# Transformer layer with attention, normalisation and an NF4-quantised gated feed-forward network

A Trainium2 kernel in raw Bass, and a series of changes to it. Each change is traced through the code, then its result is given.

The kernel projects 2048 tokens of width `E` = 512 to queries, keys and values in `NBK` = 4 blocks of 512. It then runs attention in half-blocks of 256 tokens, normalises, and applies a gated feed-forward network in `NS` steps. Beside this work, units of the feed-forward weights are loaded into two-slot `nf_w`, divided by block maxima kept in `nf_max`, rounded in `LEVELS` = 15 levels, one per NF4 bound, by the scalar and vector engines, scaled, and stored to `dq_d`. Each engine runs its own program, and semaphores raised on completion order every access across engines and DMA queues. The attention buffers, among them `v_bd_0` and `v_bd_1`, are allocated over the closed projection stack, so GpSimd clears these two only after waits on the last accesses to the projection buffers beneath them.

## The inputs

The reference program's inputs, by name, type and shape:

~~~text
L0_attn_hidden_states: float32 [4, 512, 512]
L0_attn_wq: float32 [512, 512]
L0_attn_bq: float32 [512]
L0_attn_wk: float32 [512, 512]
L0_attn_bk: float32 [512]
L0_attn_wv: float32 [512, 512]
L0_attn_bv: float32 [512]
L0_attn_wl: float32 [512, 512]
L0_attn_bl: float32 [512]
L0_ffn_w1: float32 [1376, 512]
L0_ffn_w2: float32 [1376, 512]
L0_ffn_w3: float32 [512, 1376]
~~~

## The kernel

This version passes the check below. Parts that the changes do not touch are left out, as marked.

~~~python
from contextlib import ExitStack
import numpy as np
import concourse.bass as bass
from concourse import mybir
F32 = mybir.dt.float32
F32R = mybir.dt.float32r
BF16 = mybir.dt.bfloat16
ALU = mybir.AluOpType
ACT = mybir.ActivationFunctionType
AX = mybir.AxisListType
P = 128
NF4 = np.array([-1.0, -0.6961928009986877, -0.5250730514526367, -0.39491748809814453,
                -0.28444138169288635, -0.18477343022823334, -0.09105003625154495, 0.0,
                0.07958029955625534, 0.16093020141124725, 0.24611230194568634,
                0.33791524171829224, 0.44070982933044434, 0.5626170039176941,
                0.7229568362236023, 1.0], dtype=np.float32)
BOUNDS = (NF4[:-1] + NF4[1:]) * np.float32(0.5)
LEVELS = len(BOUNDS)
QBLOCK = 64
EPS = 1e-5
TINY = 1.2e-38
STEEP = float(2.0 ** 64)
def level_bound(i):
    b = BOUNDS[i]
    return float(b if NF4[i + 1] > 0 else np.nextafter(b, np.float32(2.0), dtype=np.float32))
def layer_kernel(nc, x, wq, bq, wk, bk, wv, bv, w1, w2, w3, out):
    B, S, E = x.shape
    T = B * S
    KC = E // P
    H, D = 32, 16
    HID = w1.shape[0]
    NJ = -(-HID // P)
    HLAST = HID - (NJ - 1) * P
    Q4 = 4
    BK, TB = 512, 256
    NBK, NHB = T // BK, T // TB
    TI, GI = TB // Q4, 16
    NG = TI // GI
    GG = NHB * NG
    DV = D + 1
    MV = Q4 * DV
    Q_RUNS = ((0, 3), (0, 2), (0, 1))
    K_RUNS = ((0, 3), (1, 2), (2, 1))
    KS = D * 6
    TS = TB + 16
    GROUPS = [range(0, 4), range(4, 8), range(8, NJ)]
    NJG = 4
    STEPS = [(g, b, j) for g in range(len(GROUPS)) for b in range(NBK) for j in GROUPS[g]]
    NS = len(STEPS)
    BLOCK_OF = [g * NBK + b for g, b, _ in STEPS]
    LAST_STEP = [max(s for s in range(NS) if BLOCK_OF[s] == n) for n in range(3 * NBK)]
    FIRST_STEP = [min(s for s in range(NS) if BLOCK_OF[s] == n) for n in range(3 * NBK)]
    def rows_of(j):
        return HLAST if j == NJ - 1 else P
    UNITS = []
    for g, js in enumerate(GROUPS):
        UNITS += [("w", g, j) for j in js] + [("t", g, t) for t in range(2)]
    NU = len(UNITS)
    NU0 = len(GROUPS[0]) + 2
    def valid(g):
        return min(HID, P * (GROUPS[g][-1] + 1)) - P * GROUPS[g][0]
    def even_width(g):
        return -(-valid(g) // QBLOCK) * QBLOCK
    def odd_width(g):
        return -(-(valid(g) + QBLOCK // 2) // QBLOCK) * QBLOCK
    def width(u):
        kind, g, _ = UNITS[u]
        return 2 * E if kind == "w" else even_width(g) + odd_width(g)
    def parts_of(u):
        kind, _, j = UNITS[u]
        return rows_of(j) if kind == "w" else P
    WMAX = max(width(u) for u in range(NU))
    NBMAX = WMAX // QBLOCK
    NY = 3
    NQK, NV, NPV = 6, 4, 4
    TV = TI + 8
# ... lines 77 to 79 left out
    qk_d = nc.dram_tensor("qk_parts", [2, NHB, 3 * E, TS], BF16, kind="Internal").ap()
    v_d = nc.dram_tensor("v_blocks", [NHB, E, TB], F32, kind="Internal").ap()
    dq_d = nc.dram_tensor("dequantised", [NU, P, WMAX], F32, kind="Internal").ap()
    x1_d = nc.dram_tensor("x1_parts", [NBK, P, 2, KC, BK], F32, kind="Internal").ap()
    LV_P = [1, 1, 1, 1, 1, 1, 1, 1, 1, 2, 2, 2] * NBK
    LV_P[:4] = [0, 1, 1, 1]
    LV_A = [2] * GG
    for b in range(NBK - 1):
        LV_A[8 * b + 10:8 * b + 13] = [1, 1, 1]
    LV_F = [(2, 3)] * (8 * NJG) + [(0, 0)] * (NS - 8 * NJG)
    TURNS = [("w", 0, c) for c in range(KC)] + [("x", 0, c) for c in range(KC)]
# ... lines 91 to 95 left out
    HEADS = [range(0, 7), range(7, 14), range(14, 21), range(21, 28), range(28, 32)]
    CT_AT, XT_AT, MOMENTS_AT, NORM_AT, F_AT = {}, {}, {}, {}, {}
# ... lines 98 to 104 left out
    LATE = {8 * b + 8 + k: 8 * b + 13 for b in range(NBK - 1) for k in range(2)}
    CONTEXT_AT = {}
# ... lines 107 to 110 left out
    T_UNITS = [u for u in range(NU0) if UNITS[u][0] == "t"]
    W_UNITS = [u for u in range(NU0) if UNITS[u][0] == "w"]
# ... lines 113 to 116 left out
    F_TURNS = {0: [("xt", NBK - 1, 0), ("xt", NBK - 1, 1)], 1: [("xt", NBK - 1, 2), ("xt", NBK - 1, 3)]}
# ... lines 118 to 124 left out
    RELOAD_AT = {}
# ... lines 126 to 135 left out
    TURN = {key: n for n, key in enumerate(TURNS)}
    HIGH = {key: n for n, key in enumerate(k for k in TURNS if k[0] != "ct")}
    with ExitStack() as both, ExitStack() as proj, ExitStack() as att:
        def sb(name, shape, dt, stack=both):
            return stack.enter_context(nc.sbuf_tensor(name, shape, dt))
        def sem(name):
            return both.enter_context(nc.semaphore(name))
        def bank(name, n):
            return both.enter_context(nc.psum_tensor(name, [P, n, 512], F32))
        ident = sb("ident", [P, P], F32)
        bias = sb("bias", [P, 3, KC], F32)
        bound_b = sb("bound_b", [P, LEVELS], F32)
        half_neg = sb("half_neg", [P, Q4], F32)
        st6 = sb("st6", [P, Q4, 6], F32)
        mv = sb("mv", [P, Q4, 2], F32)
        ve = sb("ve", [P, Q4], F32)
        rstd = sb("rstd", [P, Q4], F32)
        nmr = sb("nmr", [P, Q4], F32)
        crec = sb("crec", [P, 2, 7 * Q4], F32)
        smax = sb("smax", [P, 2, GI], F32)
        nf_max = sb("nf_max", [P, 2, NBMAX], F32)
        nf_den = sb("nf_den", [P, NBMAX], F32)
        nf_rec = sb("nf_rec", [P, NBMAX], F32)
        part = sb("part", [P, T // P, E], F32)
        nf_w = sb("nf_w", [P, 2, WMAX], F32)
        nf_acc = sb("nf_acc", [P, WMAX], F32)
        nf_st = sb("nf_st", [P, WMAX], F32)
        nf_y = sb("nf_y", [P, NY, WMAX], F32)
        w_hl = [sb(f"w_hl{i}", [P, 2, KC, E], F32R, proj) for i in range(3)]
        x_hl = [sb(f"x_hl{i}", [P, 2, KC, BK], F32R, proj) for i in range(2)]
        qk_p = sb("qk_p", [P, NQK, 3, BK + TS - TB], BF16, proj)
        qk_r = sb("qk_r", [P, 3, BK], F32, proj)
        v_t = sb("v_t", [P, NV, BK], F32, proj)
        room = sb("room", [P, 2200], F32, proj)
        wst = sb("wst", [P, 2, KC, E], F32, proj)
        proj.close()
        st_0 = [sb(n, [KS, H, TS], BF16, att) for n in ("q_st0", "k_st0")]
        st_1 = [sb(n, [KS, H, TS], BF16, att) for n in ("q_st1", "k_st1")]
        stacks = (st_0, st_1)
        ctx = sb("ctx", [MV, H, P], F32, att)
        prob = sb("prob", [P, 2, GI, H], F32, att)
        probT = sb("probT", [P, 2, GI, H], F32, att)
        y_tmp = sb("y_tmp", [P, 7 * Q4 * D], F32, att)
        x1_st = sb("x1_st", [P, 2, 2, BK], F32R, att)
        v_bd_1 = sb("v_bd_1", [P, MV, TV], F32, att)
        v_bd_0 = sb("v_bd_0", [P, MV, TV], F32, att)
# ... lines 182 to 262 left out
        s_out = sem("s_out")
        def wait(eng, s, value):
            if value > 0:
                eng.wait_ge(s, value)
        def of_slot(n, slot, slots):
            return (n - slot + slots - 1) // slots
        def parts_stored(eng, tiles):
            for r in range(NQK):
                wait(eng, s_stq[r], 32 * of_slot(tiles, r, NQK))
        def values_stored(eng, tiles):
            for r in range(NV):
                wait(eng, s_stv[r], 16 * of_slot(tiles, r, NV))
        def x1_stored(eng, b):
            for r in range(2):
                eng.wait_ge(s_stx[r], 16 * 2 * (b + 1))
        def slot_of(i, part):
            return part if i == 0 else 2 - part
        def psum_free(eng, tau):
            b, k = divmod(tau, 3 * KC)
            if k < 2 * KC:
                eng.wait_ge(s_qr, 2 * KC * b + k + 1)
            else:
                eng.wait_ge(s_vev, KC * b + k - 2 * KC + 1)
        def down_over(eng, step):
            n = BLOCK_OF[step]
            if step == LAST_STEP[n]:
                eng.wait_ge(s_sum, Q4 * (n + 1))
            else:
                eng.wait_ge(s_down, step + 1 - n)
        def blocks(t):
            return t.rearrange("p (b k) -> p b k", k=QBLOCK)
        def turn_bank(key):
            return ps_t[:, TURN[key] % 2]
# ... lines 296 to 311 left out
        def cols(b, e=None):
            return slice(Q4 * b, Q4 * b + Q4)
        block = both.enter_context(nc.Block())
        @block.sync
        def _(sp):
            loaded = [0]
            def load_x(b):
                for e in range(2):
                    sp.dma_start(part[TI * e:TI * e + TI, cols(b)],
                                 xf[BK * b + TB * e:BK * b + TB * e + TB, :].rearrange("(q i) f -> i q f", q=Q4)
                                 ).then_inc(s_x[b], 16)
            def load_unit():
                u = loaded[0]
                if u == NU:
                    return
                loaded[0] += 1
                kind, g, k = UNITS[u]
                wait(sp, s_ny, LEVELS * (u - 1))
                if kind == "w":
                    for w in range(2):
                        sp.dma_start(nf_w[0:parts_of(u), u % 2, E * w:E * w + E],
                                     (w1, w2)[w][P * k:P * k + parts_of(u), :]).then_inc(s_nld[u % 2], 16)
                else:
                    rows = w3_pairs[P * k:P * k + P]
                    first, n, odd = P * GROUPS[g][0], even_width(g), odd_width(g)
                    sp.dma_start(nf_w[:, u % 2, 0:n], rows[:, first:first + n]).then_inc(s_nld[u % 2], 16)
                    first += HID - QBLOCK // 2
                    sp.dma_start(nf_w[:, u % 2, n:n + odd], rows[:, first:first + odd]).then_inc(s_nld[u % 2], 16)
            def levels(n, state=[0]):
                state[0] += n
                while loaded[0] < NU and state[0] >= LEVELS * (loaded[0] - 1):
                    load_unit()
            def store_unit(u):
                sp.wait_ge(s_dq, u + 1)
                sp.dma_start(dq_d[u, 0:parts_of(u), 0:width(u)], nf_st[0:parts_of(u), 0:width(u)]).then_inc(s_dst, 16)
            stored = [0]
            def store_units(slot):
                while stored[0] < NU and finished[stored[0]] < slot:
                    store_unit(stored[0])
                    stored[0] += 1
            def reload(u):
                kind, g, k = UNITS[u]
                sp.wait_ge(s_dst, 16 * (u + 1))
                if kind == "w":
                    at = P * (k - GROUPS[g][0])
                    for w in range(2):
                        sp.dma_start(f1[g % 2][1][0:parts_of(u), w, :, at:at + P].bitcast(F32),
                                     dq_d[u, 0:parts_of(u), E * w:E * w + E].rearrange("p (c k) -> p c k", c=KC)
                                     ).then_inc(s_rld[u], 16)
                else:
                    for r, first in enumerate((0, even_width(g) + QBLOCK // 2)):
# ... lines 363 to 366 left out
                        if valid(g) % P:
                            sp.dma_start(home[:, whole, 0:valid(g) % P],
                                         dq_d[u, :, first + P * whole:first + valid(g)]).then_inc(s_rld[u], 16)
            def load_stack(i, hb):
                stack, runs, s_ld = stacks[hb % 2][i], (Q_RUNS, K_RUNS)[i], (s_ldq, s_ldk)[i][hb % 2]
                row = 0
                for first, n in runs:
                    sp.dma_start(stack[row:row + D * n].rearrange("r h t -> r (h t)"),
                                 qk_d[i, hb, first * E:(first + n) * E].rearrange("(r h) t -> r (h t)", h=H)
                                 ).then_inc(s_ld, 16)
                    row += D * n
            def load_v(hb):
                for q in range(Q4):
                    sp.dma_start(v_bd[hb % 2][32 * q:32 * q + 32, DV * q:DV * q + D, 0:TI],
                                 v_d[hb].rearrange("(d t) s -> t d s", d=D)[:, :, TI * q:TI * q + TI]
                                 ).then_inc(s_ldv[hb % 2], 16)
# ... lines 383 to 392 left out
            for tau in range(3 * KC * NBK + 1):
                b, k = divmod(tau - 1, 3 * KC)
                if tau and k < 2 * KC:
# ... lines 396 to 398 left out
                    for e in range(2):
                        sp.dma_start(qk_d[i, 2 * b + e].rearrange("(a f) t -> f a t", a=3)[P * m:P * m + P],
                                     qk_p[:, n % NQK, :, TB * e:TB * e + TS]).then_inc(s_stq[n % NQK], 16)
                elif tau:
                    m = k - 2 * KC
                    n = KC * b + m
                    sp.wait_ge(s_vev, n + 1)
                    sp.dma_start(v_d[2 * b:2 * b + 2, P * m:P * m + P].rearrange("e f t -> f e t"),
                                 v_t[:, n % NV].rearrange("p (e t) -> p e t", e=2)).then_inc(s_stv[n % NV], 16)
                store_units(tau - len(LV_P) - len(LV_A))
                if tau < len(LV_P):
                    levels(LV_P[tau])
            sp.wait_ge(s_proj, 3 * KC * NBK - KC)
            parts_stored(sp, 2 * KC)
            load_stack(0, 0)
            sp.wait_ge(s_proj, 3 * KC * NBK)
            load_stack(1, 0)
            values_stored(sp, KC)
            sp.wait_ge(s_vzero, 1 + Q4)
            load_v(0)
            load_stack(0, 1)
            load_stack(1, 1)
            for G in range(GG):
                hb, g = divmod(G, NG)
                store_units(G - len(LV_A))
                levels(LV_A[G])
                if g == 1 and hb + 1 < NHB:
                    if hb:
                        sp.wait_ge(s_pv, NG * hb)
                    else:
                        sp.wait_ge(s_vzero, 2 + 2 * Q4)
                    values_stored(sp, KC * ((hb + 1) // 2 + 1))
                    load_v(hb + 1)
                if g == 3 and hb + 2 < NHB:
                    sp.wait_ge(s_score, NG * hb + NG)
                    parts_stored(sp, 2 * KC * ((hb + 2) // 2 + 1))
                    load_stack(0, hb + 2)
                    load_stack(1, hb + 2)
                if G == GG - NG:
                    sp.wait_ge(s_score, GG - NG)
                    for u in T_UNITS + W_UNITS:
                        reload(u)
                for key in XT_AT.get(G, []):
                    _, b, c = key
                    sp.wait_ge(s_tl, TURN[key] + 1)
                    sp.dma_start(x1_d[b, :, :, c], x1_st[:, c % 2].bitcast(F32)).then_inc(s_stx[c % 2], 16)
            def load_x1(n):
                if n == 0:
                    sp.wait_ge(s_score, GG)
                elif n == 1:
                    sp.wait_ge(s_tr, TURN[("ct", NBK - 1, len(HEADS) - 1)] + 1)
                else:
                    sp.wait_ge(s_up, LAST_STEP[n - 2] + 1)
                x1_stored(sp, n % NBK)
                sp.dma_start(x1_hl[n % 2][:].bitcast(F32), x1_d[n % NBK]).then_inc(s_ldx[n % 2], 16)
            def store_out(b, q):
                sp.wait_ge(s_o, Q4 * b + q + 1)
                for e in range(2):
                    t0 = BK * b + TB * e + TI * q
                    sp.dma_start(of[t0:t0 + TI, :], part[TI * e:TI * e + TI, Q4 * b + q]).then_inc(s_out, 16)
            load_x1(0)
            load_x1(1)
            for s in range(NS):
# ... lines 462 to 464 left out
                if s == 0:
                    sp.wait_ge(s_pv, GG)
                if s == NBK * NJG + 1:
                    sp.wait_ge(s_sum, Q4 * NBK)
                for u in RELOAD_AT.get(s, []):
                    reload(u)
                for key in F_TURNS.get(s, []):
                    if key[0] == "xt":
                        _, bb, c = key
                        sp.wait_ge(s_tl, TURN[key] + 1)
                        sp.dma_start(x1_d[bb, :, :, c], x1_st[:, c % 2].bitcast(F32)).then_inc(s_stx[c % 2], 16)
                n = BLOCK_OF[s]
# ... lines 477 to 482 left out
                store_out(NBK - 1, q)
            sp.wait_ge(s_out, 16 * 2 * Q4 * NBK)
        @block.gpsimd
        def _(pool):
            pool.memset(qk_p[:, :, :, BK:], 0.0).then_inc(s_pad, 1)
            pool.memset(ident[:], 0.0).then_inc(s_ident, 1)
            pool.wait_ge(s_ident, 1)
            pool.affine_select(out=ident[:], in_=ident[:], compare_op=ALU.not_equal, fill=1.0, base=0,
                               pattern=[[-1, P]], channel_multiplier=1).then_inc(s_ident, 1)
            for i in range(LEVELS):
                pool.memset(bound_b[:, i:i + 1], -level_bound(i) * STEEP).then_inc(s_const, 1)
            pool.memset(half_neg[:], -0.5).then_inc(s_const, 1)
            pool.wait_ge(s_tr, TURN[("w", 2, KC - 1)] + 1)
            for slot in range(2):
                if slot:
                    pool.wait_ge(s_vzero, 1 + Q4)
                    pool.wait_ge(s_ql, 2 * KC * NBK)
                    parts_stored(pool, 2 * KC * NBK)
                    values_stored(pool, KC * NBK)
                pool.memset(v_bd[slot][:], 0.0).then_inc(s_vzero, 1)
                pool.wait_ge(s_vzero, (1 + Q4) * slot + 1)
                for q in range(Q4):
                    pool.memset(v_bd[slot][32 * q:32 * q + 32, DV * q + D], 1.0).then_inc(s_vzero, 1)
            for b in range(NBK):
                pool.wait_ge(s_ve, b + 1)
                pool.wait_ge(s_const, LEVELS + 1)
                pool.tensor_tensor(rstd[:], ve[:], half_neg[:], ALU.pow).then_inc(s_rstd, 1)
            for n in range(Q4 * NBK):
                q = n % Q4
                pool.wait_ge(s_ve2, n + 1)
                wait(pool, s_o, n - Q4 + 1)
                pool.tensor_tensor(rstd[:, q:q + 1], ve[:, q:q + 1], half_neg[:, 0:1], ALU.pow).then_inc(s_rstd2, 1)
        @block.scalar
        def _(act):
            level = [0]
            def steep(n):
                for at in range(level[0], min(level[0] + n, LEVELS * NU)):
                    u, i = divmod(at, LEVELS)
                    p, w = parts_of(u), width(u)
                    if i == 0:
                        act.wait_ge(s_nnorm, u + 1)
                    wait(act, s_nacc, at - NY + 1)
                    act.activation(nf_y[0:p, at % NY, 0:w], nf_w[0:p, u % 2, 0:w], ACT.Identity,
                                   bias=bound_b[0:p, i:i + 1], scale=STEEP).then_inc(s_ny, 1)
                level[0] = min(level[0] + n, LEVELS * NU)
            def high(key):
                act.wait_ge(s_tr, TURN[key] + 1)
                kind, k, c = key
                if kind == "w":
# ... lines 532 to 536 left out
                elif kind == "xt":
                    wait(act, s_stx[c % 2], 16 * (2 * k + c // 2))
                    dst, src = x1_st[:, c % 2, 0], turn_bank(key)
                else:
# ... lines 541 to 543 left out
                    if g == 0:
                        act.wait_ge(s_score, GG)
                    elif g == 1:
                        x1_stored(act, NBK - 1)
# ... lines 548 to 550 left out
            def part_high(n):
                b, k = divmod(n, 2 * KC)
                i, m = divmod(k, KC)
                tau = 3 * KC * b + k
                act.wait_ge(s_proj, tau + 1)
                wait(act, s_stq[n % NQK], 32 * (n // NQK))
                act.activation(qk_p[:, n % NQK, slot_of(i, 0), 0:BK], ps_p[:, tau % 3], ACT.Identity,
                               bias=bias[:, i, m:m + 1]).then_inc(s_qh, 1)
            def part_middle(n):
                i = n % (2 * KC) // KC
                act.wait_ge(s_qr, n + 1)
                act.activation(qk_p[:, n % NQK, slot_of(i, 1), 0:BK], qk_r[:, n % 3], ACT.Copy).then_inc(s_qm, 1)
            def value(n):
                b, m = divmod(n, KC)
                tau = 3 * KC * b + 2 * KC + m
                act.wait_ge(s_proj, tau + 1)
                wait(act, s_stv[n % NV], 16 * (n // NV))
                act.activation(v_t[:, n % NV], ps_p[:, tau % 3], ACT.Identity, bias=bias[:, 2, m:m + 1]
                               ).then_inc(s_vev, 1)
            def exp(G):
                act.wait_ge(s_ssub, G + 1)
                act.activation(prob[:, G % 2], prob[:, G % 2], ACT.Exp, scale=1.0 / float(np.sqrt(np.float32(D)))
                               ).then_inc(s_exp, 1)
            def context(G):
                hb, g = divmod(G, NG)
                b, e = divmod(hb, 2)
                act.wait_ge(s_pv, G + 1)
                if e == 0 and g == 0 and b:
                    act.wait_ge(s_tr, TURN[("ct", b - 1, len(HEADS) - 1)] + 1)
                at = TI * e + GI * g
                act.activation(ctx[:, :, at:at + GI],
                               ps_p[0:MV, (G + 3) % NPV].rearrange("p (i h) -> p h i", h=H), ACT.Copy
                               ).then_inc(s_ctx, 1)
            def norm_1(b):
                act.wait_ge(s_nmr, b + 1)
                for q in range(Q4):
                    t = part[:, Q4 * b + q]
                    act.activation(t, t, ACT.Identity, bias=nmr[:, q:q + 1], scale=rstd[:, q:q + 1]
                                   ).then_inc(s_x1, 1)
            def norm_2(b, q):
                act.wait_ge(s_nmr2, Q4 * b + q + 1)
                t = part[:, Q4 * b + q]
                act.activation(t, t, ACT.Identity, bias=nmr[:, q:q + 1], scale=rstd[:, q:q + 1]).then_inc(s_o, 1)
            def load_w(i):
                w = (wq, wk, wv)[i].rearrange("(h m q) e -> q h m e", m=KC, q=Q4)
                for q in range(Q4):
                    act.dma_start(wst[32 * q:32 * q + 32, i % 2], w[q]).then_inc(s_w[i], 16)
# ... lines 598 to 602 left out
            for c in range(KC):
                high(("x", 0, c))
            act.wait_ge(s_const, LEVELS + 1)
            act.wait_ge(s_bias, 16 * 3 * Q4)
            for tau in range(3 * KC * NBK):
# ... lines 608 to 643 left out
            for s in range(NS):
# ... lines 645 to 647 left out
                if s == 0:
                    act.wait_ge(s_y, len(HEADS) * NBK)
                wait(act, s_hl, s - 1)
                act.activation(silu[0:rows, s % 2], ps_s[0:rows, 0], ACT.Silu).then_inc(s_silu, 1)
                steep(LV_F[s][0])
# ... lines 653 to 665 left out
        def _(pe):
            def three(dst, wh, wl, rh, rl, start, stop):
                pe.matmul(dst, wh, rh, start=start, stop=False)
                pe.matmul(dst, wh, rl, start=False, stop=False)
                return pe.matmul(dst, wl, rh, start=False, stop=stop)
            def turn(key):
                n = TURN[key]
                wait(pe, s_tl, n - 1)
                kind, k, c = key
                dst = turn_bank(key)
# ... lines 676 to 692 left out
                else:
                    u, s = k, c
                    kind, g, k = UNITS[u]
                    pe.wait_ge(s_rld[u], 64 if kind == "t" and valid(g) % P else 32)
                    if kind == "w":
                        rows, jj = rows_of(k), k - GROUPS[g][0]
# ... lines 699 to 701 left out
                    else:
                        for a, j in enumerate(GROUPS[g][2 * s:2 * s + 2]):
                            src = f3[g % 2][1][:, 2 * s + a, TB * k:TB * k + TB].bitcast(F32)
                            for r in range(2):
                                t = pe.transpose(dst[0:rows_of(j), TB * a + P * r:TB * a + P * r + P],
                                                 src[:, P * r:P * r + rows_of(j)], ident[:])
                t.then_inc(s_tr, 1)
            def project(tau):
                b, k = divmod(tau, 3 * KC)
                i, m = divmod(k, KC)
                if tau >= 3:
                    psum_free(pe, tau - 3)
                if k == 0:
                    pe.wait_ge(s_th, HIGH[("x", b, KC - 1)] + 1)
                    pe.wait_ge(s_tl, TURN[("x", b, KC - 1)] + 1)
                if b == 0 and m == 0:
                    pe.wait_ge(s_th, HIGH[("w", i, KC - 1)] + 1)
                    pe.wait_ge(s_tl, TURN[("w", i, KC - 1)] + 1)
                w, xx = w_hl[i], x_hl[b % 2]
                for c in range(KC):
# ... lines 722 to 724 left out
            def scores(G):
                hb, g = divmod(G, NG)
                if g == 0:
                    pe.wait_ge(s_ldq[hb % 2], 16 * 3 * (hb // 2 + 1))
                    pe.wait_ge(s_ldk[hb % 2], 16 * 3 * (hb // 2 + 1))
                wait(pe, s_ssub, G - 1)
                q_st, k_st = stacks[hb % 2]
                for i in range(GI):
# ... lines 733 to 737 left out
            def values(G):
                hb, g = divmod(G, NG)
                if G == 0:
                    pe.wait_ge(s_vev, KC * NBK)
                if g == 0:
                    pe.wait_ge(s_ldv[hb % 2], 16 * Q4 * (hb // 2 + 1))
                pe.wait_ge(s_probT, G + 1)
                wait(pe, s_ctx, G - NPV + 1)
                for i in range(GI):
                    t = pe.matmul(ps_p[0:MV, (G + 3) % NPV, i * H:(i + 1) * H], v_bd[hb % 2][:, :, g * GI + i],
                                  probT[:, G % 2, i], start=True, stop=True)
                t.then_inc(s_pv, 1)
            def gate_up(s):
# ... lines 751 to 754 left out
                if b == 0:
                    last = ("f", UNITS.index(("w", g, j)), 1)
                    pe.wait_ge(s_th, HIGH[last] + 1)
                    pe.wait_ge(s_tl, TURN[last] + 1)
                xx = x1_hl[n % 2]
                for w, s_done in enumerate((s_gate, s_up)):
                    if s == 0:
                        pe.wait_ge(s_ssub, GG)
                    wait(pe, (s_silu, s_hid)[w], s)
                    fh, fl = (t[:, w, :, jj * P:jj * P + rows] for t in f1[g % 2])
                    for c in range(KC):
# ... lines 766 to 768 left out
            def down(s):
# ... lines 770 to 773 left out
                if b == 0 and s == FIRST_STEP[n]:
                    last = ("f", UNITS.index(("t", g, 1)), 1)
                    pe.wait_ge(s_th, HIGH[last] + 1)
                    pe.wait_ge(s_tl, TURN[last] + 1)
                if s == 0:
                    pe.wait_ge(s_ctx, GG)
                fh, fl = (t[0:rows, jj] for t in f3[g % 2])
                for q in range(Q4):
                    if s == FIRST_STEP[n]:
                        wait(pe, s_drain, Q4 * (n - 1) + q + 1)
                    hh, hl = (hid_hl[0:rows, s % 2, a, q * P:(q + 1) * P] for a in range(2))
                    t = three(ps_p[:, q], hh, hl, fh, fl, s == FIRST_STEP[n], s == LAST_STEP[n])
# ... lines 786 to 818 left out
            for key in TAIL_3:
                turn(key)
            for s in range(NS):
                gate_up(s)
                for key in F_TURNS.get(s, []):
                    turn(key)
                if s:
                    down(s - 1)
            down(NS - 1)
        @block.vector
        def _(dve):
            level = [0]
            def biggest(u):
                p, w = parts_of(u), width(u)
                dve.wait_ge(s_nld[u % 2], 32 * (u // 2 + 1))
                dve.tensor_reduce(nf_max[0:p, u % 2, 0:w // QBLOCK], blocks(nf_w[0:p, u % 2, 0:w]), AX.X, ALU.max,
                                  apply_absolute_value=True).then_inc(s_nmax, 1)
            def denominator(u):
                p, nb = parts_of(u), width(u) // QBLOCK
                dve.wait_ge(s_nmax, u + 1)
                dve.tensor_scalar(nf_den[0:p, 0:nb], nf_max[0:p, u % 2, 0:nb], TINY, None, ALU.max
                                  ).then_inc(s_nden, 1)
            def reciprocal(u):
                p, nb = parts_of(u), width(u) // QBLOCK
                dve.wait_ge(s_nden, u + 1)
                dve.reciprocal(nf_rec[0:p, 0:nb], nf_den[0:p, 0:nb]).then_inc(s_nrec, 1)
            def normalise(u):
                p, w = parts_of(u), width(u)
                dve.wait_ge(s_nrec, u + 1)
                v = blocks(nf_w[0:p, u % 2, 0:w])
                dve.tensor_tensor(v, v, nf_rec[0:p, 0:w // QBLOCK].unsqueeze(2).to_broadcast(
                    [p, w // QBLOCK, QBLOCK]), ALU.mult).then_inc(s_nnorm, 1)
            def scale(u):
                p, w = parts_of(u), width(u)
                dve.wait_ge(s_nacc, LEVELS * (u + 1))
                wait(dve, s_dst, 16 * u)
                dve.tensor_tensor(blocks(nf_st[0:p, 0:w]), blocks(nf_acc[0:p, 0:w]),
                                  nf_max[0:p, u % 2, 0:w // QBLOCK].unsqueeze(2).to_broadcast(
                                      [p, w // QBLOCK, QBLOCK]), ALU.mult).then_inc(s_dq, 1)
            BEFORE = {9: biggest, 10: denominator, 11: reciprocal, 12: normalise}
            def lift(n):
                for at in range(level[0], min(level[0] + n, LEVELS * NU)):
                    u, i = divmod(at, LEVELS)
                    p, w = parts_of(u), width(u)
                    acc, y = nf_acc[0:p, 0:w], nf_y[0:p, at % NY, 0:w]
                    dve.wait_ge(s_ny, at + 1)
                    if i == 0:
                        wait(dve, s_dq, u)
                        dve.tensor_scalar(acc, y, float(NF4[1]), float(NF4[0]), ALU.min, ALU.max
                                          ).then_inc(s_nacc, 1)
                    else:
                        dve.wait_ge(s_nacc, at)
                        dve.scalar_tensor_tensor(out=acc, in0=y, scalar=float(NF4[i + 1]), in1=acc,
                                                 op0=ALU.min, op1=ALU.max).then_inc(s_nacc, 1)
                    if i in BEFORE and u + 1 < NU:
                        BEFORE[i](u + 1)
                    if i == LEVELS - 1:
                        scale(u)
                level[0] = min(level[0] + n, LEVELS * NU)
            def low(key):
                dve.wait_ge(s_th, HIGH[key] + 1)
                kind, k, c = key
                src = turn_bank(key)
                if kind == "w":
                    hi, lo = w_hl[k][:, 0, c], w_hl[k][:, 1, c]
                elif kind == "x":
                    hi, lo = x_hl[k % 2][:, 0, c], x_hl[k % 2][:, 1, c]
                elif kind == "xt":
                    hi, lo = x1_st[:, c % 2, 0], x1_st[:, c % 2, 1]
                else:
                    src, (hi, lo) = turn_shape(key)
                dve.tensor_tensor(lo, src, hi.bitcast(F32), ALU.subtract).then_inc(s_tl, 1)
            def part_rest(n):
                b, k = divmod(n, 2 * KC)
                i, m = divmod(k, KC)
                dve.wait_ge(s_qh, n + 1)
                dve.scalar_tensor_tensor(out=qk_r[:, n % 3], in0=ps_p[:, (3 * KC * b + k) % 3],
                                         scalar=bias[:, i, m:m + 1], in1=qk_p[:, n % NQK, slot_of(i, 0), 0:BK],
                                         op0=ALU.add, op1=ALU.subtract).then_inc(s_qr, 1)
            def part_low(n):
                i = n % (2 * KC) // KC
                dve.wait_ge(s_qm, n + 1)
                dve.tensor_tensor(qk_p[:, n % NQK, slot_of(i, 2), 0:BK], qk_r[:, n % 3], qk_p[:, n % NQK, slot_of(i, 1), 0:BK],
                                  ALU.subtract).then_inc(s_ql, 1)
            def scores_of(G):
                return ps_s[:, G % 2].rearrange("p (i t) -> p i t", t=H)
            def highest(G):
                dve.wait_ge(s_score, G + 1)
                dve.tensor_reduce(smax[:, G % 2], scores_of(G), AX.X, ALU.max).then_inc(s_smax, 1)
            def shift(G):
                dve.wait_ge(s_smax, G + 1)
                dve.tensor_tensor(prob[:, G % 2], scores_of(G), smax[:, G % 2].unsqueeze(2).to_broadcast([P, GI, H]),
                                  ALU.subtract).then_inc(s_ssub, 1)
            def swap(G):
                dve.wait_ge(s_exp, G + 1)
                wait(dve, s_pv, G - 1)
                dve.transpose(probT[:, G % 2].rearrange("p i h -> p (i h)"),
                              prob[:, G % 2].rearrange("p i h -> p (i h)")).then_inc(s_probT, 1)
            def add_context(key):
                _, b, k = key
                hs = HEADS[k]
                n, h = len(HEADS) * b + k, len(hs)
                dve.wait_ge(s_tr, TURN[key] + 1)
                src = turn_bank(key)[:, 0:h * MV].rearrange("p (h q d) -> p h q d", q=Q4, d=DV)
                rec = crec[:, k % 2, 0:h * Q4].rearrange("p (h q) -> p h q", q=Q4)
                dve.reciprocal(rec, src[:, :, :, D]).then_inc(s_crec, 1)
                dve.wait_ge(s_crec, n + 1)
                tmp = y_tmp[:, 0:h * Q4 * D].rearrange("p (h q d) -> p h q d", q=Q4, d=D)
                dve.tensor_tensor(tmp, src[:, :, :, 0:D], rec.unsqueeze(3).to_broadcast([P, h, Q4, D]), ALU.mult
                                  ).then_inc(s_tl, 1)
                dve.wait_ge(s_tl, TURN[key] + 1)
                y = part[:, cols(b), D * hs[0]:D * (hs[-1] + 1)].rearrange("p q (h d) -> p h q d", d=D)
                dve.tensor_tensor(y, y, tmp, ALU.add).then_inc(s_y, 1)
            def moments(b):
                dve.wait_ge(s_y, len(HEADS) * (b + 1))
                for q in range(Q4):
                    dve.bn_stats(st6[:, q], part[:, Q4 * b + q]).then_inc(s_bn, 1)
                for q in range(Q4):
                    dve.wait_ge(s_bn, Q4 * b + q + 1)
                    dve.bn_aggr(mv[:, q], st6[:, q]).then_inc(s_mv, 1)
                dve.wait_ge(s_mv, Q4 * (b + 1))
                dve.tensor_scalar(ve[:], mv[:, :, 1], EPS, None, ALU.add).then_inc(s_ve, 1)
            def mean_shift(b):
                dve.wait_ge(s_rstd, b + 1)
                dve.scalar_tensor_tensor(out=nmr[:], in0=mv[:, :, 0], scalar=-1.0, in1=rstd[:],
                                         op0=ALU.mult, op1=ALU.mult).then_inc(s_nmr, 1)
            for c in range(KC):
                low(("w", 0, c))
            for c in range(KC):
                low(("x", 0, c))
            for step in (biggest, denominator, reciprocal, normalise):
                step(0)
            dve.wait_ge(s_bias, 16 * 3 * Q4)
            for tau in range(3 * KC * NBK):
                b, k = divmod(tau, 3 * KC)
                i, m = divmod(k, KC)
                if b == 0 and i < 2:
                    low(("w", i + 1, m))
                elif b + 1 < NBK and i == 2:
                    low(("x", b + 1, m))
                if i < 2:
                    n = 2 * KC * b + k
                    part_rest(n)
# ... lines 962 to 995 left out
            def drain(n):
                b = n % NBK
                for q in range(Q4):
# ... lines 999 to 1001 left out
                    if n >= 2 * NBK:
# ... lines 1003 to 1007 left out
                        dve.wait_ge(s_mv2, a)
                        dve.tensor_scalar(ve[:, q:q + 1], mv[:, q, 1:2], EPS, None, ALU.add).then_inc(s_ve2, 1)
                if n >= 2 * NBK:
                    for q in range(Q4):
# ... lines 1012 to 1016 left out
            for s in range(NS):
# ... lines 1018 to 1023 left out
                h = silu[0:rows, s % 2]
                dve.tensor_tensor(h, h, ps_s[0:rows, 1], ALU.mult).then_inc(s_hid, 1)
                lift(LV_F[s][0])
                dve.wait_ge(s_hh, s + 1)
# ... lines 1028 to 1033 left out
_INS = ["L0_attn_hidden_states", "L0_attn_wq", "L0_attn_bq", "L0_attn_wk", "L0_attn_bk", "L0_attn_wv",
        "L0_attn_bv", "L0_ffn_w1", "L0_ffn_w2", "L0_ffn_w3"]
def kernel(**inputs):
# ... lines 1037 to 1040 left out
    for name in _INS:
        a = np.ascontiguousarray(inputs[name])
        arrays[f"in_{name}"] = a
        args.append(nc.dram_tensor(f"in_{name}", a.shape, mybir.dt.from_np(a.dtype), kind="ExternalInput").ap())
    shape = inputs["L0_attn_hidden_states"].shape
    args.append(nc.dram_tensor("out_0", shape, F32, kind="ExternalOutput").ap())
# ... lines 1047 to 1050 left out
~~~

## The check

Each version is built for the chip and then run in the instruction-level simulator with its race detector on. The run must end, and the outputs must be finite and agree with the reference within bounds. A version can fail by a data race (a PSUM bank conflict among them), a semaphore race, a deadlock, NaN or inf, wrong values, a read of memory that it has not written, or a refusal by the build. The simulator fills memory that was never written with NaN and refuses most reads of bytes that still belong to an earlier tile.

## Change 1, to the kernel above

~~~diff
--- before.py
+++ after.py
@@ -158,8 +158,7 @@
         nf_rec = sb("nf_rec", [P, NBMAX], F32)
         part = sb("part", [P, T // P, E], F32)
         nf_w = sb("nf_w", [P, 2, WMAX], F32)
-        nf_acc = sb("nf_acc", [P, WMAX], F32)
-        nf_st = sb("nf_st", [P, WMAX], F32)
+        nf_acc = sb("nf_acc", [P, 2, WMAX], F32)
         nf_y = sb("nf_y", [P, NY, WMAX], F32)
         w_hl = [sb(f"w_hl{i}", [P, 2, KC, E], F32R, proj) for i in range(3)]
         x_hl = [sb(f"x_hl{i}", [P, 2, KC, BK], F32R, proj) for i in range(2)]
@@ -343,7 +342,7 @@
                     load_unit()
             def store_unit(u):
                 sp.wait_ge(s_dq, u + 1)
-                sp.dma_start(dq_d[u, 0:parts_of(u), 0:width(u)], nf_st[0:parts_of(u), 0:width(u)]).then_inc(s_dst, 16)
+                sp.dma_start(dq_d[u, 0:parts_of(u), 0:width(u)], nf_acc[0:parts_of(u), u % 2, 0:width(u)]).then_inc(s_dst, 16)
             stored = [0]
             def store_units(slot):
                 while stored[0] < NU and finished[stored[0]] < slot:
@@ -492,8 +491,30 @@
             for i in range(LEVELS):
                 pool.memset(bound_b[:, i:i + 1], -level_bound(i) * STEEP).then_inc(s_const, 1)
             pool.memset(half_neg[:], -0.5).then_inc(s_const, 1)
-            pool.wait_ge(s_tr, TURN[("w", 2, KC - 1)] + 1)
-            for slot in range(2):
+            pool.wait_ge(s_const, LEVELS + 1)
+            level = [0]
+            def normalise(u):
+                p, w = parts_of(u), width(u)
+                pool.wait_ge(s_nrec, u + 1)
+                v = blocks(nf_w[0:p, u % 2, 0:w])
+                pool.tensor_tensor(v, v, nf_rec[0:p, 0:w // QBLOCK].unsqueeze(2).to_broadcast(
+                    [p, w // QBLOCK, QBLOCK]), ALU.mult).then_inc(s_nnorm, 1)
+            def scale(u):
+                p, w = parts_of(u), width(u)
+                pool.wait_ge(s_nacc, LEVELS * (u + 1))
+                acc = blocks(nf_acc[0:p, u % 2, 0:w])
+                pool.tensor_tensor(acc, acc,
+                                   nf_max[0:p, u % 2, 0:w // QBLOCK].unsqueeze(2).to_broadcast(
+                                       [p, w // QBLOCK, QBLOCK]), ALU.mult).then_inc(s_dq, 1)
+            def around(n):
+                for at in range(level[0], min(level[0] + n, LEVELS * NU)):
+                    u, i = divmod(at, LEVELS)
+                    if i == 8 and u + 1 < NU:
+                        normalise(u + 1)
+                    if i == LEVELS - 1:
+                        scale(u)
+                level[0] = min(level[0] + n, LEVELS * NU)
+            def clear(slot):
                 if slot:
                     pool.wait_ge(s_vzero, 1 + Q4)
                     pool.wait_ge(s_ql, 2 * KC * NBK)
@@ -503,10 +524,25 @@
                 pool.wait_ge(s_vzero, (1 + Q4) * slot + 1)
                 for q in range(Q4):
                     pool.memset(v_bd[slot][32 * q:32 * q + 32, DV * q + D], 1.0).then_inc(s_vzero, 1)
-            for b in range(NBK):
-                pool.wait_ge(s_ve, b + 1)
-                pool.wait_ge(s_const, LEVELS + 1)
-                pool.tensor_tensor(rstd[:], ve[:], half_neg[:], ALU.pow).then_inc(s_rstd, 1)
+                pool.wait_ge(s_vzero, (1 + Q4) * (slot + 1))
+            normalise(0)
+            for tau in range(3 * KC * NBK):
+                if tau == 3 * KC:
+                    pool.wait_ge(s_tr, TURN[("w", 2, KC - 1)] + 1)
+                    clear(0)
+                around(LV_P[tau])
+            clear(1)
+            for G in range(GG):
+                around(LV_A[G] // 2)
+                if G in MOMENTS_AT:
+                    b = MOMENTS_AT[G]
+                    pool.wait_ge(s_ve, b + 1)
+                    pool.tensor_tensor(rstd[:], ve[:], half_neg[:], ALU.pow).then_inc(s_rstd, 1)
+                around(LV_A[G] - LV_A[G] // 2)
+            pool.wait_ge(s_ve, NBK)
+            pool.tensor_tensor(rstd[:], ve[:], half_neg[:], ALU.pow).then_inc(s_rstd, 1)
+            for s in range(NS):
+                around(sum(LV_F[s]))
             for n in range(Q4 * NBK):
                 q = n % Q4
                 pool.wait_ge(s_ve2, n + 1)
@@ -842,28 +878,15 @@
                 p, nb = parts_of(u), width(u) // QBLOCK
                 dve.wait_ge(s_nden, u + 1)
                 dve.reciprocal(nf_rec[0:p, 0:nb], nf_den[0:p, 0:nb]).then_inc(s_nrec, 1)
-            def normalise(u):
-                p, w = parts_of(u), width(u)
-                dve.wait_ge(s_nrec, u + 1)
-                v = blocks(nf_w[0:p, u % 2, 0:w])
-                dve.tensor_tensor(v, v, nf_rec[0:p, 0:w // QBLOCK].unsqueeze(2).to_broadcast(
-                    [p, w // QBLOCK, QBLOCK]), ALU.mult).then_inc(s_nnorm, 1)
-            def scale(u):
-                p, w = parts_of(u), width(u)
-                dve.wait_ge(s_nacc, LEVELS * (u + 1))
-                wait(dve, s_dst, 16 * u)
-                dve.tensor_tensor(blocks(nf_st[0:p, 0:w]), blocks(nf_acc[0:p, 0:w]),
-                                  nf_max[0:p, u % 2, 0:w // QBLOCK].unsqueeze(2).to_broadcast(
-                                      [p, w // QBLOCK, QBLOCK]), ALU.mult).then_inc(s_dq, 1)
-            BEFORE = {9: biggest, 10: denominator, 11: reciprocal, 12: normalise}
+            BEFORE = {6: biggest, 7: denominator, 8: reciprocal}
             def lift(n):
                 for at in range(level[0], min(level[0] + n, LEVELS * NU)):
                     u, i = divmod(at, LEVELS)
                     p, w = parts_of(u), width(u)
-                    acc, y = nf_acc[0:p, 0:w], nf_y[0:p, at % NY, 0:w]
+                    acc, y = nf_acc[0:p, u % 2, 0:w], nf_y[0:p, at % NY, 0:w]
                     dve.wait_ge(s_ny, at + 1)
                     if i == 0:
-                        wait(dve, s_dq, u)
+                        wait(dve, s_dst, 16 * (u - 1))
                         dve.tensor_scalar(acc, y, float(NF4[1]), float(NF4[0]), ALU.min, ALU.max
                                           ).then_inc(s_nacc, 1)
                     else:
@@ -872,8 +895,6 @@
                                                  op0=ALU.min, op1=ALU.max).then_inc(s_nacc, 1)
                     if i in BEFORE and u + 1 < NU:
                         BEFORE[i](u + 1)
-                    if i == LEVELS - 1:
-                        scale(u)
                 level[0] = min(level[0] + n, LEVELS * NU)
             def low(key):
                 dve.wait_ge(s_th, HIGH[key] + 1)
@@ -946,7 +967,7 @@
                 low(("w", 0, c))
             for c in range(KC):
                 low(("x", 0, c))
-            for step in (biggest, denominator, reciprocal, normalise):
+            for step in (biggest, denominator, reciprocal):
                 step(0)
             dve.wait_ge(s_bias, 16 * 3 * Q4)
             for tau in range(3 * KC * NBK):
~~~

The change moves `normalise` and `scale` from the vector engine to GpSimd, drops `nf_st`, and makes `nf_acc` a two-slot buffer that is scaled in place and stored from. Two things are to be checked: whether `scale(u - 1)` has read its `nf_max` slot before `biggest(u + 1)` overwrites it, and whether GpSimd's new order of `around`, `clear` and `rstd` work leaves no circular wait.

`nf_max` has two slots chosen by `u % 2`, so `biggest(5)` writes the slot that `scale(3)` reads. That read is now a GpSimd instruction behind `s_nacc` >= 60. The vector engine issues `biggest(5)` at level 6 of unit 4. Ahead of it, `wait(dve, s_dst, 16 * (u - 1))` gives 48, the stores of units 0 to 2. The `s_ny` waits of unit 4 carry `s_nnorm` >= 5, which is `normalise(4)`, and GpSimd issues that at level 8 of unit 3, before `scale(3)` at level 14. The wait on `s_nld[1]` rests on `s_ny` >= 60 in `load_unit`. None of these covers `scale(3)`, so unit 3's maxima can be replaced before they are read.

`LV_P` sums to 59, so `clear(1)` also stands between `normalise(4)` and `scale(3)`. Levels 0 to 58 need from GpSimd its opening constants and no more than `normalise(0)` to `normalise(3)` and `scale(0)` to `scale(2)`, all ahead of `clear(1)`. `rstd` needs `s_ve` from `moments`, which waits for `s_y` and its own statistics. No circle closes there; the fault is the unordered write of `nf_max`.

Verdict: it fails with a data race.

Result: the version failed with a data race.

~~~text
RaceCondition: Single-core race (core 0)
WRITE(nf_max) without proper synchronization with prior op READ(nf_max) which is Pool instruction #43, but this WRITE is only synchronized with Pool instructions through #37.
Prior Instruction I-710 :  PL TensorTensor wait:S[s_nacc]>=60 out=[dt.float32@nf_acc_set+1088:[[2176, 128], [1, 1024]]] in=[dt.float32@nf_acc_set+1088:[[2176, 128], [1, 1024]], dt.float32@nf_max_set+17:[[34, 128], [1, 16], [0, 64]]] op=AluOpType.mult  update:S[s_dq]++1
Current Instruction I-8457 : DVE TensorReduce wait:S[s_nld1]>=96 out=[dt.float32@nf_max_set+17:[[34, 128], [1, 17]]] in=[dt.float32@nf_w_set+1088:[[2176, 128], [64, 17], [1, 64]]] op=AluOpType.max axis=AxisListType.X apply_absolute_value=True  update:S[s_nmax]++1
~~~

## Change 2, to the kernel above

~~~diff
--- before.py
+++ after.py
@@ -166,7 +166,6 @@
         qk_p = sb("qk_p", [P, NQK, 3, BK + TS - TB], BF16, proj)
         qk_r = sb("qk_r", [P, 3, BK], F32, proj)
         v_t = sb("v_t", [P, NV, BK], F32, proj)
-        room = sb("room", [P, 2200], F32, proj)
         wst = sb("wst", [P, 2, KC, E], F32, proj)
         proj.close()
         st_0 = [sb(n, [KS, H, TS], BF16, att) for n in ("q_st0", "k_st0")]
~~~

The change removes the buffer `room` from the projection stack, so `wst` is allocated directly after `v_t`. Two things are to be checked: whether every buffer that `v_bd_0` now overlays is finished with when GpSimd passes its `s_tr` wait, and whether the waits before the `v_bd_1` memset cover the last accesses to `qk_r`, `v_t` and the part of `wst` now beneath it.

Per partition, counted from the start of the projection stack, `w_hl`, `x_hl`, `qk_p`, `qk_r` and `v_t` end at byte 115264, so `wst` now takes 115264 to 131648. On the attention stack `v_bd_1` takes 104192 to 123776 and `v_bd_0` takes 123776 to 143360. `v_bd_0` therefore meets the upper 7872 bytes of `wst` and no other projection buffer. `wst` feeds the weight turns, and `s_tr` >= `TURN[("w", 2, KC - 1)] + 1` counts the last of them. The vector engine's `low` calls take the weights in the order 0, 1, 2. The memset of `v_bd_0` follows every use of `wst`.

`v_bd_1` lies over the last 2880 bytes of `qk_r`, all 8192 of `v_t` and the first 8512 of `wst`. `part_low` is the last reader of `qk_r`, and `s_ql` >= 32 counts all 32 calls. `values_stored(pool, KC * NBK)` waits for 64 on each of four `s_stv`, four stores per slot of `v_t`. The part of `wst` is covered by the `s_tr` wait, which GpSimd has already passed before slot 0. All three regions are free.

Verdict: it passes the check.

Result: the version passed the check.

## Change 3, to the kernel above

~~~diff
--- before.py
+++ after.py
@@ -831,6 +831,7 @@
             def biggest(u):
                 p, w = parts_of(u), width(u)
                 dve.wait_ge(s_nld[u % 2], 32 * (u // 2 + 1))
+                wait(dve, s_dq, u - 1)
                 dve.tensor_reduce(nf_max[0:p, u % 2, 0:w // QBLOCK], blocks(nf_w[0:p, u % 2, 0:w]), AX.X, ALU.max,
                                   apply_absolute_value=True).then_inc(s_nmax, 1)
             def denominator(u):
~~~

The change makes `biggest(u)` wait until `s_dq` reaches `u - 1` before it writes its slot of `nf_max`. Two things are to be checked: whether the `scale` calls that bring `s_dq` to that count precede `biggest(u)` in the vector engine's program, and whether the `s_dst` waits inside those calls can be met without work that follows `biggest(u)`.

`biggest(u)` for `u` > 0 is called from `lift` at level 9 of unit `u - 1`, through `BEFORE`. Its count `u - 1` stands for `scale(0)` to `scale(u - 2)`, and each `scale` is issued at level 14 of its own unit. For `biggest(5)` the count is 4: `scale(3)` follows level 59 overall, `biggest(5)` follows level 69. Between them, at level 60, `wait(dve, s_dq, u)` has already asked for 4. For `biggest(0)` and `biggest(1)` the counts are -1 and 0, which `wait` skips. Every awaited `scale` precedes the wait in the vector engine's own program.

`scale(3)` waits for `s_dst` >= 48, the stores of units 0 to 2. `store_unit(2)` in turn waits for `s_dq` >= 3, raised by `scale(2)` at level 44. The vector engine passes its waits in program order, so it comes to `biggest(5)` only after level 60 has seen `s_dq` at 4, with `scale(3)` and its store wait behind it. The new wait finds its count already reached, and no work after `biggest(5)` is needed for it.

Verdict: it passes the check.

Result: the version passed the check.
